# A change to a kernel

A Trainium2 kernel in Tile. Each change is traced through the code before it is run; then its result is given, and at the end why.

## The inputs

From the reference program:

~~~python
kernel_name = 'mk_conv_seq_d2_conv_nchw256_6d8f5b'
~~~

The reference program's inputs, by name, type and shape:

~~~text
x: float32 [4, 256, 64, 64]
L0_conv_wq: float32 [32, 256]
L0_conv_bq: float32 [32]
L0_conv_wk: float32 [32, 256]
L0_conv_bk: float32 [32]
L0_conv_wv: float32 [256, 256]
L0_conv_bv: float32 [256]
L0_conv_gamma: float32 [1]
L1_conv_gn1_w: float32 [256]
L1_conv_gn1_b: float32 [256]
L1_conv_f_w: float32 [96, 256]
L1_conv_f_b: float32 [96]
L1_conv_v_w: float32 [96, 256]
L1_conv_v_b: float32 [96]
L1_conv_proj_w: float32 [256, 96]
L1_conv_proj_b: float32 [256]
L1_conv_sim_alpha: float32 []
L1_conv_sim_beta: float32 []
L1_conv_ls1: float32 [256]
L1_conv_gn2_w: float32 [256]
L1_conv_gn2_b: float32 [256]
L1_conv_mlp_w1: float32 [1024, 256]
L1_conv_mlp_b1: float32 [1024]
L1_conv_mlp_w2: float32 [256, 1024]
L1_conv_mlp_b2: float32 [256]
L1_conv_ls2: float32 [256]
L1_conv_dw_w: float32 [256]
L1_conv_dw_g: float32 [256]
L1_conv_dw_b: float32 [256]
L1_conv_dw_m: float32 [256]
L1_conv_dw_v: float32 [256]
L1_conv_pw_w: float32 [256, 256]
L1_conv_pw_g: float32 [256]
L1_conv_pw_b: float32 [256]
L1_conv_pw_m: float32 [256]
L1_conv_pw_v: float32 [256]
~~~

## The kernel

This version passes the check below. Parts that the changes do not touch are left out, as marked.

~~~python
from contextlib import ExitStack
import concourse.bass as bass
import concourse.tile as tile
from concourse import mybir
from concourse.masks import make_identity
from concourse._compat import with_exitstack
F32 = mybir.dt.float32
F32R = mybir.dt.float32r
AF = mybir.ActivationFunctionType
ALU = mybir.AluOpType
AX = mybir.AxisListType
P = 128
B, C, H, W = 4, 256, 64, 64
N = H * W
KC = C // P
NB = 512
NBLK = N // NB
XT = 1024
D = 32
HEADS, HD = 4, 24
ED = HEADS * HD
HID = 4 * C
GN_EPS = 1e-5
BN_EPS = 1e-3
L2_EPS = 1e-12
RG, GRP = 4, N // NB
LEAD, SLOTS = 11, 10
SEVEN = 7
QW = NB // 2
B21, B11, B12, B22 = range(4)
PAIR = slice(B11, B12 + 1), slice(B21, B22 + 1, 3)
PC = [
    "gn1_w", "gn1_b", "gn2_w", "gn2_b", "ls1", "proj_b", "ls2", "mlp_b2",
    "dw_w", "dw_g", "dw_b", "dw_m", "dw_v", "pw_g", "pw_b", "pw_m", "pw_v",
]
PV = {"b1": 0, "f_b": 8, "bq": 9, "bk": 10, "alpha": 11, "beta": 12, "gamma": 13}
NPV = 14
K_H4, K_H64, K_BD, K_POOL = 0, 4, 68, 164
NK = 676
@with_exitstack
def attention_then_cluster_block(
    ctx: ExitStack,
    tc: tile.TileContext,
    x: bass.AP,
    wqk: bass.AP,
    wv: bass.AP,
    wfv: bass.AP,
    wproj: bass.AP,
    w1: bass.AP,
    w2: bass.AP,
    wpw: bass.AP,
    pc: bass.AP,
    pv: bass.AP,
    bv: bass.AP,
    v_b: bass.AP,
    consts: bass.AP,
    out: bass.AP,
):
    nc = tc.nc
    PSUM = bass.MemoryType.PSUM
    const = ctx.enter_context(tc.tile_pool(name="const", bufs=1))
    big = ctx.enter_context(tc.tile_pool(name="big", bufs=1))
    spool = ctx.enter_context(tc.tile_pool(name="spool", bufs=3 + SLOTS))
    swap = ctx.enter_context(tc.tile_pool(name="swap", bufs=1))
    work = ctx.enter_context(tc.tile_pool(name="work", bufs=2))
    small = ctx.enter_context(tc.tile_pool(name="small", bufs=2))
    ps_s = ctx.enter_context(tc.tile_pool(name="ps_s", bufs=2, space=PSUM))
    ps_a = ctx.enter_context(tc.tile_pool(name="ps_a", bufs=1, space=PSUM))
    ps_m = ctx.enter_context(tc.tile_pool(name="ps_m", bufs=2, space=PSUM))
    dram = ctx.enter_context(tc.tile_pool(name="dram", bufs=2, space=bass.MemoryType.DRAM))
    def everywhere(dst, rows, name):
        d = dram.tile([NB], F32, tag="row", name=f"row_{name}")
        nc.sync.dma_start(out=d.rearrange("(a b) -> a b", b=D), in_=rows)
        nc.sync.dma_start(out=dst, in_=d.partition_broadcast(P))
    def load_x(b, t, dma=nc.sync):
        xb = x[b].rearrange("(k p) h w -> p k (h w)", p=P)
        xt = spool.tile([P, KC, XT], F32, tag="s", name=f"x_{b}_{t}")
        for k in range(KC):
            dma.dma_start(out=xt[:, k, :], in_=xb[:, k, t * XT : (t + 1) * XT])
        return xt
    probe = const.tile([P, 1], F32, name="probe")
    nc.gpsimd.memset(probe, 1.0)
    behind = []
    def loaded(name, ap, shape):
        t = const.tile(shape, F32, name=name)
        behind.append(lambda: nc.sync.dma_start(out=t, in_=ap))
        return t
    xs0 = [load_x(0, 0)]
    wqk_s = const.tile([P, KC, 2, D], F32, name="wqk_s")
    for k in range(KC):
        nc.scalar.dma_start(out=wqk_s[:, k], in_=wqk[k * P : (k + 1) * P, :, :D])
    wv_s = const.tile([P, KC, C], F32, name="wv_s")
    nc.sync.dma_start(out=wv_s, in_=wv.rearrange("(k p) m -> p k m", p=P))
    bqk_s = const.tile([P, 2], F32, name="bqk_s")
# ... lines 95 to 102 left out
    pc_s = const.tile([P, KC, len(PC)], F32, name="pc_s")
    nc.gpsimd.dma_start(out=pc_s, in_=pc.rearrange("(k p) n -> p k n", p=P))
    h64 = loaded("h64", consts[:, K_H64:K_BD], [P, 64])
    pool_w = const.tile([P, 8, 32], F32, name="pool_w")
# ... lines 107 to 114 left out
    def load_mix(b):
        own_w["mix"] = swap.tile([P, KC, 2, 2 * ED + 32], F32, tag="mix", name=f"mix_{b}")
        for f in range(2):
            nc.sync.dma_start(
                out=own_w["mix"][:, :, f, 16 : 16 + 2 * ED],
                in_=wfv.rearrange("(k p) m -> p k m", p=P),
            )
    fvb = const.tile([P, 2 * ED], F32, name="fvb")
    wproj_s = const.tile([ED + 1, C], F32, name="wproj_s")
# ... lines 124 to 140 left out
    ident = const.tile([P, P], F32, name="ident")
    make_identity(nc, ident)
    ones = const.tile([P, P], F32, name="ones")
    nc.gpsimd.memset(ones, 1.0)
    avg = const.tile([P, P], F32, name="avg")
    nc.gpsimd.memset(avg, 1.0 / P)
    left = const.tile([P, P], F32, name="left")
    nc.vector.tensor_tensor(left, ident, avg, ALU.subtract)
    rank = const.tile([P, 4], F32, name="rank")
    for m in range(4):
        nc.gpsimd.memset(rank[:, m : m + 1], 4.0 - m)
    def par(name, k=None):
        i = PC.index(name)
        return pc_s[:, :, i] if k is None else pc_s[:, k, i : i + 1]
    def pvc(name, p=P, off=0):
        i = PV[name] + off
        return pv_s[:p, i : i + 1]
    def rsqrt(dst, src, eps, meanwhile=lambda: None):
        nc.vector.tensor_scalar(dst, src, eps, None, ALU.add)
        nc.scalar.activation(dst, dst, AF.Sqrt)
        meanwhile()
        nc.vector.reciprocal(dst, dst)
    dw_d = const.tile([P, KC], F32, name="dw_d")
    dw_e = const.tile([P, KC], F32, name="dw_e")
    pw_s = const.tile([P, KC], F32, name="pw_s")
    pw_e = const.tile([P, KC], F32, name="pw_e")
    lsb1 = const.tile([P, KC], F32, name="lsb1")
    ab = const.tile([P, 2], F32, name="ab")
    wf_t = const.tile([ED, C], F32, name="wf_t")
    fb_w = pv_s[:ED, PV["f_b"] : PV["f_b"] + 1].to_broadcast([ED, P])
    def load_mlp(b):
        w1_s = own_w["w1"] = swap.tile([P, KC, HID], F32, tag="w1", name=f"w1_{b}")
        w2_s = own_w["w2"] = swap.tile([P, HID // P, C], F32, tag="w2", name=f"w2_{b}")
        nc.sync.dma_start(out=w1_s, in_=w1.rearrange("(k p) m -> p k m", p=P))
        nc.sync.dma_start(out=w2_s, in_=w2.rearrange("(k p) m -> p k m", p=P))
        own_w["q"] = [
            w1_s[:, k, h * HID // 2 : (h + 1) * HID // 2] for k in range(KC) for h in range(2)
        ]
    def turn_mlp():
        _, w_cd, _, w_d = own_w["q"]
        nc.gpsimd.tensor_tensor(w_cd, w_cd, w_d, ALU.add)
        nc.gpsimd.tensor_scalar(w_d, w_d, -1.0, None, ALU.mult)
    def roots():
        for s, v in ((dw_d, "dw_v"), (pw_s, "pw_v")):
            rsqrt(s, par(v), BN_EPS)
        table(AF.Exp)
# ... lines 187 to 200 left out
    def wf():
        tps = ps_m.tile([P, NB], F32, tag="m", name="wf_p")
        for k in range(KC):
            nc.tensor.transpose(
                tps[:ED, k * P : (k + 1) * P], own_w["mix"][:, k, 0, 16 : 16 + ED], ident
            )
        nc.tensor.matmul(tps[:, C : C + ED], fb_w, ident[:ED, :ED], start=True, stop=True)
        nc.scalar.copy(wf_t, tps[:ED, :C])
        nc.scalar.copy(fvb[:, :ED], tps[:, C : C + ED])
    gab = const.tile([P, 2 * KC], F32, name="gab")
    def table(f):
        nc.scalar.activation(probe, probe, f)
    def group_norm(b, which, stats, fill, between=lambda: None, meanwhile=lambda: None):
        nm = f"{which}_{b}"
        mv = small.tile([P, 2], F32, tag="mv", name=f"mv_{nm}")
        nc.vector.bn_aggr(mv, stats.rearrange("p i s -> p (i s)"))
        ps1 = ps_a.tile([P, NB], F32, tag="a0", name=f"gnm_{nm}")
# ... lines 218 to 220 left out
        dv = small.tile([P, 2], F32, tag="dv", name=f"dv_{nm}")
# ... lines 222 to 227 left out
        ps2 = ps_a.tile([P, NB], F32, tag="a1", name=f"gnv_{nm}")
        nc.tensor.matmul(ps2[:, 0:1], avg, mv[:, 1:2], start=True, stop=True)
        rstd = small.tile([P, 1], F32, tag="rstd", name=f"rstd_{nm}")
        rsqrt(rstd, ps2[:, 0:1], GN_EPS, meanwhile)
        fill(3 if which == "gn1" else 2)
        ga = small.tile([P, KC], F32, tag="ga", name=f"ga_{nm}")
        gb = small.tile([P, KC], F32, tag="gb", name=f"gb_{nm}")
# ... lines 235 to 237 left out
    def block(tiles, k, nb):
        o = (nb % 2) * NB
        return tiles[nb // 2][:, k, o : o + NB]
    class Parts:
        pass
    def attention(b, xs, ys):
        own = {}
        stats = small.tile([P, 2 * NBLK, 6], F32, tag="stats", name=f"st1_{b}")
        cells = small.tile([P, KC, NBLK, 4], F32, tag="cells", name=f"cells_{b}")
        qs, ks, slots, mxs, accs, tops, rdens, ts = {}, {}, {}, {}, {}, {}, {}, {}
        def projected(which, i, ps):
            col = 1 if which == "k" else 0
            for k in range(KC):
                for r in range(RG):
                    nc.tensor.matmul(
                        ps[r * D : (r + 1) * D],
                        wqk_s[:, k, col],
                        block(xs, k, 4 * i + r),
                        start=(k == 0),
                        stop=(k == KC - 1),
                    )
        def halves_of(which, i, hi, lo, ps, dma=nc.sync):
            col = 1 if which == "k" else 0
            if which not in own:
                own[which] = dram.tile([NBLK // RG, P, 4, NB], F32, tag=which, name=f"{which}_{b}")
# ... lines 263 to 271 left out
        def stacked(which, nb):
            i, r = divmod(nb, RG)
            return own[which][i, r * D : (r + 1) * D].rearrange("d c n -> (d c) n")
        def staged(name, which, dma=nc.sync):
            st = spool.tile([P, 4, NB], F32R, tag="s", name=f"st_{b}_{name}")
            ps = ps_s.tile([P, 2, NB], F32, tag="s", name=f"pr_{b}_{name}")
            for j, (w, i) in enumerate(which):
                projected(w, i, ps[:, j])
            for j, (w, i) in enumerate(which):
                halves_of(w, i, st[:, 2 * j], st[:, 2 * j + 1], ps[:, j], dma)
        def halved(which, i):
            ps = ps_m.tile([P, NB], F32, tag="m", name=f"{which}p_{b}_{i}")
            two = work.tile([P, 2, NB], F32R, tag="t13", name=f"hl_{which}_{b}_{i}")
            projected(which, i, ps)
            halves_of(which, i, two[:, 0], two[:, 1], ps)
        vps = {}
        def v_half(i):
            if i == 0:
                own["v"] = big.tile([P, N // P, C], F32, tag="v", name=f"v_{b}")
            if i % 2 == 0:
                vps[0] = ps_m.tile([P, 2, C], F32, tag="m", name=f"vp_{b}_{i // 2}")
# ... lines 293 to 303 left out
        def v_pair(i):
            v_half(2 * i)
            v_half(2 * i + 1)
        def q_block(nb):
            qs[nb] = work.tile([P, NB], F32R, tag="q", name=f"q_{b}_{nb}")
            nc.sync.dma_start(out=qs[nb].bitcast(F32), in_=stacked("q", nb))
        def k_unit(u):
            g = u % GRP
            ks[u] = big.tile([P, NB], F32R, tag="k", bufs=2, name=f"k_{b}_{u}")
            nc.sync.dma_start(out=ks[u].bitcast(F32), in_=stacked("k", g))
        def begun(u):
            if u in slots:
                return
            nb, g = divmod(u, GRP)
            if u + 1 < units:
                k_unit(u + 1)
            pool, tag = {SLOTS: (swap, "w1"), SLOTS + 1: (swap, "w2")}.get(
                u % (SLOTS + 2), (spool, "s")
            )
            slots[u] = pool.tile([P, 4, 2, QW], F32, tag=tag, name=f"s_{b}_{u}")
            if g == 0:
                tops[nb] = work.tile([P, 2, NB], F32, tag="top", bufs=1, name=f"top_{b}_{nb}")
        def products(u, h):
            sc = ps_s.tile([P, 2, NB], F32, tag="s", name=f"sc_{b}_{u}_{h}")
            k_s = ks[u]
            for r in range(2):
                nc.tensor.matmul(
                    sc[:, r, :],
                    k_s[:, (2 * h + r) * P : (2 * h + r + 1) * P],
                    qs[u // GRP],
                    start=True,
                    stop=True,
                )
            return sc
        def tiles(t):
            return t.rearrange("p r (h n) -> p r h n", h=2)
        def kept(u, h, sc):
            nc.scalar.copy(slots[u][:, PAIR[h]].rearrange("p h r n -> p r h n"), tiles(sc))
        held, saved = [], {}
        def highest_of(nb, src):
            top = tiles(tops[nb])
            if nb not in saved:
                saved[nb] = src
                return
            nc.vector.tensor_tensor(top, src, top if saved[nb] is None else saved[nb], ALU.max)
            saved[nb] = None
        def caught(n):
            for f in held[:n]:
                f()
            del held[:n]
        def half(u, h, kept_only=False):
            nb, g = divmod(u, GRP)
            if h == 0:
                begun(u)
# ... lines 358 to 366 left out
            return lambda: None
        def score(u, hooks=None, later=None):
            if hooks is None:
                for h in range(2):
                    half(u, h)()
                return
            begun(u)
            nb, g = divmod(u, GRP)
            s, top = slots[u], tops[nb]
            scs = [products(u, h) for h in range(2)]
            kept(u, 0, scs[0])
            hooks.append(lambda: kept(u, 1, scs[1]))
            def tile_of(h, i):
                return s[:, PAIR[h], i]
            def top_of(i):
                return top[:, i].rearrange("p (h n) -> p h n", h=2)
            for h in range(1 if g == 0 else 0, 2):
                for i in range(2):
                    later.append(
                        lambda h=h, i=i: nc.vector.tensor_tensor(
                            top_of(i), tile_of(0, i) if g == 0 else top_of(i), tile_of(h, i), ALU.max
                        )
                    )
        def fold(nb):
            caught(len(held))
            top = tops[nb]
            nc.vector.tensor_tensor(top[:, 0], top[:, 0], top[:, 1], ALU.max)
        def turned_over(nb, tp):
            top = tops.pop(nb)
            for j in range(4):
                nc.tensor.transpose(tp[:, j, :], top[:, 0, j * P : (j + 1) * P], ident)
            return tp
        def across(nb, tag="w2", tp=None):
            if tp is None:
                tp = turned_over(nb, ps_m.tile([P, 4, P], F32, tag="m", name=f"tt_{b}_{nb}"))
            mx = small.tile([P, 4], F32, tag="mx", name=f"mx_{b}_{nb}")
            nc.vector.tensor_reduce(mx, tp, AX.X, ALU.max)
            dg = work.tile([P, 4, P], F32, tag=tag, bufs=1, name=f"dg_{b}_{nb}")
# ... lines 405 to 411 left out
        def spare():
            if "few" not in own:
                own["few"] = swap.tile([P, 7, P], F32, tag="mix", name=f"few_{b}")
                nc.gpsimd.memset(own["few"][:, :3], 0.0)
            return own["few"]
# ... lines 417 to 431 left out
        def rows(one, low, dst, name):
            nc.vector.transpose(low[:D, :D], one)
            everywhere(dst, low[:16, :D], name)
        def highest(nb):
            top = tops.pop(nb)
            low = spare()[:, nb % 2]
            steps = reduced(top[:, 0], top[:, 1], low, ALU.max, nc.scalar.copy)
            next(steps)
            yield
            next(steps)
            yield
            one = next(steps)
            mb = work.tile([P, NB], F32, tag="w2", bufs=1, name=f"mr_{b}_{nb}")
            rows(one, low, mb, f"mx_{b}_{nb}")
            yield mb
        def known(mb):
            nc.scalar.copy(own["hold"][:, 0], mb)
        def spread(nb, dg):
            if nb == 0:
                own["hold"] = ps_s.tile([P, 2, NB], F32, tag="s", name=f"hold_{b}")
            nc.tensor.matmul(
                own["hold"][:, 0], ones, dg.rearrange("p j n -> p (j n)"), start=True, stop=True
            )
        def exps(u, between=lambda: None):
            s = slots[u]
            mb = own["hold"][:, 0].rearrange("p (h n) -> p h n", h=2).unsqueeze(2)
            for j in range(2):
                sh = s[:, PAIR[j]]
                nc.vector.tensor_tensor(sh, sh, mb.to_broadcast([P, 2, 2, QW]), ALU.subtract)
                if j == 0:
                    between()
            if u % GRP < SEVEN:
                b12 = own["hold"][:, 1].rearrange("p (r n) -> p r n", r=2)
                nc.scalar.activation(b12, s[:, B12], AF.Exp)
# ... lines 466 to 469 left out
        def plus(out, x, y, op=ALU.add):
            nc.gpsimd.tensor_tensor(out, x, y, op)
        def factors(u):
            nb, g = divmod(u, GRP)
            s = slots[u]
            if g == 0:
                accs[nb] = work.tile([P, 2, 2, QW], F32, tag="acc", bufs=1, name=f"acc_{b}_{nb}")
            one, both = accs[nb][:, 0], accs[nb][:, 1]
            if g >= SEVEN:
                if g == SEVEN:
                    plus(both, both, one, ALU.subtract)
                for acc, q in ((both, B11), (one, B12), (both, B21), (one, B22)):
                    eng = nc.vector if acc is one and nb == NBLK - 1 else nc.gpsimd
                    eng.tensor_tensor(acc, acc, s[:, q], ALU.add)
                return
            b12 = own["hold"][:, 1].rearrange("p (r n) -> p r n", r=2).unsqueeze(1)
            t31[u] = work.tile([P, 2, 2, QW], F32, tag="t13", name=f"t13_{b}_{u}")
            t4s[u] = work.tile([P, 2, QW], F32, tag="t4", bufs=1, name=f"t4_{b}_{u}")
# ... lines 488 to 497 left out
        def left(g):
            v = own["v"][:, RG * g : RG * (g + 1)].rearrange("p (j r) (h n) -> p j h r n", j=2, h=2)
            return v[:, 0, 0], v[:, 1, 0], v[:, 0, 1], v[:, 1, 1]
        def sums(g):
            if "sums" not in own:
                own["sums"] = [
                    spool.tile([P, GRP, 2, P], F32, tag="s", name=f"sum{j}_{b}") for j in range(3)
# ... lines 505 to 513 left out
        def weigh(u, av, part):
            g, s = u % GRP, slots[u]
            if g >= SEVEN:
                c = part // 2
                for t in (0, 1) if part % 2 == 0 else (2, 3):
                    apart = c == 1 and g == SEVEN and t == 0
                    for h in (slice(0, 1), slice(1, 2)) if apart else (slice(0, 2),):
                        nc.tensor.matmul(
# ... lines 522 to 524 left out
                            start=False,
                            stop=(g == GRP - 1 and t == RG - 1),
                        )
                return
# ... lines 529 to 549 left out
        def gather(nb):
            acc = accs.pop(nb)
            rdens[nb] = work.tile([P, NB], F32, tag="rden", bufs=1, name=f"rden_{b}_{nb}")
            for h in range(2):
                plus(rdens[nb][:, h * QW : (h + 1) * QW], acc[:, 1 - h, 0], acc[:, 1 - h, 1])
        def evict(nb, av, i):
            if i == 0:
                ts[nb] = work.tile([P, 4, QW], F32, tag="t", bufs=1, name=f"t_{b}_{nb}")
            nc.scalar.activation(
                ts[nb][:, (slice(0, 4, 3), slice(1, 3))[i]],
                av[i].rearrange("p (h n) -> p h n", h=2),
                AF.Identity,
                scale=pvc("gamma"),
            )
        def combine(nb, eng):
            t = ts[nb]
            eng.tensor_tensor(t[:, 1], t[:, 1], t[:, 0], ALU.subtract)
            eng.tensor_tensor(t[:, 3], t[:, 1], t[:, 3], ALU.subtract)
            eng.tensor_tensor(t[:, 1], t[:, 1], t[:, 2], ALU.add)
            eng.tensor_tensor(t[:, 2], t[:, 2], t[:, 3], ALU.add)
        def complete(nb, av, c):
            t = ts[nb]
            for dst, src, op in (
                ((t[:, ::3], av[2].rearrange("p (h n) -> p h n", h=2), ALU.add),),
                (
                    (t[:, 1], av[3][:, :QW], ALU.subtract),
                    (t[:, 2], av[3][:, QW:], ALU.add),
                ),
            )[c]:
                nc.vector.scalar_tensor_tensor(dst, src, pvc("gamma"), dst, ALU.mult, op)
# ... lines 580 to 592 left out
        def over(nb):
            rden = rdens[nb].rearrange("p (h n) -> p h n", h=2).unsqueeze(2)
            return rden.to_broadcast([P, 2, 2, QW])
        def leave(nb):
            t = ts[nb].rearrange("p (h k) n -> p h k n", h=2)
            nc.gpsimd.tensor_tensor(t, t, over(nb), ALU.mult)
            if "t" not in own:
                own["t"] = dram.tile([NBLK // 2, P, KC, 2, NB], F32, tag="t", name=f"att_{b}")
        def sent(nb):
            t = ts.pop(nb)
            for k in range(KC):
                nc.sync.dma_start(out=own["t"][nb // 2][:, k, nb % 2], in_=rows_of(t, k))
        def rows_of(t, k):
            return t[:, ::3] if k == 0 else t[:, 1:3]
        def load(i):
            ys.append(load_x(b, i))
        def shift(i):
            for k in range(KC):
                nc.scalar.activation(
                    ys[i][:, k], ys[i][:, k], AF.Identity, bias=gbv[:, k : k + 1]
                )
        def back(i):
            nc.gpsimd.dma_start(
                out=ys[i], in_=own["t"][i].rearrange("p k b n -> p k (b n)"), accum_op=ALU.add
            )
        def back_one(nb):
            nc.gpsimd.dma_start(
                out=block_all(nb), in_=own["t"][nb // 2][:, :, nb % 2], accum_op=ALU.add
            )
        def block_all(nb):
            o = (nb % 2) * NB
            return ys[nb // 2][:, :, o : o + NB]
        def add_one(nb):
            t = ts.pop(nb)
            for k in range(KC):
                y = block(ys, k, nb).rearrange("p (h n) -> p h n", h=2)
                nc.vector.tensor_tensor(y, y, rows_of(t, k), ALU.add)
        def seen(nb, cs=range(KC)):
            for c in cs:
                nc.vector.bn_stats(stats[:, 2 * nb + c, :], block(ys, c, nb))
        def pooled(nb):
            o = (nb % 2) * NB
            nc.vector.tensor_reduce(
                cells[:, :, nb, :],
                ys[nb // 2][:, :, o : o + NB].rearrange("p k (h a w) -> p k a h w", h=8, a=4),
                AX.XY,
                ALU.add,
            )
        units = NBLK * GRP
        dgs, t31, t4s = {}, {}, {}
        def alone():
# ... lines 644 to 652 left out
            for g in range(4):
                for f in sums(g):
                    f()
            for u in range(GRP):
                if u == 0:
                    begun(0)
# ... lines 659 to 663 left out
                if u < 6:
                    v_pair(u + GRP)
                if u > 1:
                    next(rest, None)
# ... lines 668 to 671 left out
            tp = turned_over(0, ps_m.tile([P, 4, P], F32, tag="m", name=f"tt_{b}_0"))
            half(GRP, 0)
            v_pair(14)
            dgs["dg"] = across(0, "w2", tp)
            spread(0, dgs["dg"])
            v_pair(15)
            wf()
            half(GRP, 1)
            exps(0)
            factors(0)
        def maximum():
            dgs["dg"] = across(0, "t")
        def first():
            spread(0, dgs["dg"])
        at = {}
        todo = [(p, h) for p in range(GRP + 1, units) for h in range(2)]
        for u in range(units):
            three = u in (1, 3, 9, 11)
            for part in (0, 1, 3) if three else (0, 2) if u else (1, 3):
                if todo:
                    p, h = todo.pop(0)
                    assert p <= u + LEAD
                    at[u, part] = p, h, three or not u
        assert not todo
        def due(u, part):
            if (u, part) not in at:
                return []
            p, h, kept_only = at[u, part]
            fs = [half(p, h, kept_only)]
            if h and p % GRP == GRP - 1:
                fs.append(lambda: fold(p // GRP))
            return fs
        def weighting(next_x, fill, early, begin):
# ... lines 705 to 723 left out
            for u in range(units):
                nb, g = divmod(u, GRP)
                more = nb + 1 < NBLK
                ripe = more and nb and g == 5
                short = nb == 0 and g == 6
                if g == 0:
                    done, av = av, [
                        pool.tile([P, NB], F32, tag=tag, name=f"av{c}_{b}_{nb}")
# ... lines 732 to 734 left out
                    ]
                maxima = due(u, 0)
                if g == SEVEN:
                    evict(nb, av, 0)
                    evict(nb, av, 1)
                    if nb < NBLK - 2:
                        combine(nb, nc.gpsimd)
                    gather(nb)
                if g + 1 < GRP or more:
                    exps(u + 1)
                if g == SEVEN and nb >= NBLK - 2:
                    combine(nb, nc.vector)
                for f in maxima:
                    f()
                if nb < 2 or g == 6:
# ... lines 750 to 768 left out
                if short:
                    two = ps_s.tile([P, 2, NB], F32, tag="s", name=f"tt_{b}_{nb + 1}")
# ... lines 771 to 774 left out
                if short:
                    dgs["dg"] = across(nb + 1, "w2", tp)
                if g == GRP - 1 and not more:
                    complete(nb, av, 0)
                if u == units - 2:
                    back_one(NBLK - 2)
                maxima = due(u, 2)
                if more and nb and g == GRP - 2:
                    known(mb)
                if g + 1 < GRP or more:
                    factors(u + 1)
                if ripe:
                    next(peak)
                    mb = next(peak)
                for f in maxima:
                    f()
                if (u, 0) not in at or (u, 1) in at:
                    caught(1)
                if u in views:
# ... lines 794 to 805 left out
                weigh(u, av, 3)
                if g == 3 and nb + 2 < NBLK:
                    q_block(nb + 2)
                if g == GRP - 1 and more:
                    complete(nb, av, 0)
                tail(u)
            nb = NBLK - 1
            table(AF.Sqrt)
            two = ps_s.tile([P, 2, NB], F32, tag="s", name=f"den_{b}_{nb}")
# ... lines 815 to 825 left out
            rec = work.tile([P, P], F32, tag="top", bufs=1, name=f"rec_{b}_{nb}")
# ... lines 827 to 846 left out
        parts.factors, parts.sums = factors, [lambda g=g, i=i: sums(g)[i]() for g in range(SEVEN) for i in range(4)]
        parts.score, parts.fold, parts.q_block, parts.k_unit = score, fold, q_block, k_unit
        parts.maximum, parts.first, parts.exps, parts.half = maximum, first, exps, half
        parts.projections = [lambda i=i: v_half(i) for i in range(N // P)]
# ... lines 851 to 855 left out
    def cluster(b, ys, stats, cells, rest, fill, gelu, nxt, maxima, turn):
        pool = small.tile([P, KC, 4, 4], F32, tag="pool", bufs=1, name=f"pool_{b}")
        def pooling():
            rows = cells.rearrange("p k (r two) a -> p k r two a", two=2)
            nc.vector.tensor_tensor(pool, rows[:, :, :, 0], rows[:, :, :, 1], ALU.add)
            nc.vector.tensor_scalar(pool, pool, 1.0 / 256, None, ALU.mult)
        ga, gb = group_norm(b, "gn1", stats, fill, rest, pooling)
        xns, mix = {}, own_w["mix"]
        def norm(nb):
            xns[nb] = xn = work.tile(
                [P, KC, NB], F32, tag=("t", "acc")[nb % 2], bufs=1, name=f"xn1_{b}_{nb}"
            )
            for k in range(KC):
                dst = xn[:, k, :].rearrange("p (f h w) -> p f h w", f=2, h=8)
                src = block(ys, k, nb).rearrange("p (h f w) -> p f h w", h=8, f=2)
                a, s = ga[:, k : k + 1], gb[:, k : k + 1]
                if nb < 2 and k == 0:
                    nc.vector.tensor_scalar(dst, src, a, s, ALU.mult, ALU.add)
                else:
                    nc.scalar.activation(dst, src, AF.Identity, scale=a, bias=s)
# ... lines 876 to 879 left out
        pcen = ps_a.tile([P, NB], F32, tag="a0", name=f"pcen_{b}")
# ... lines 881 to 888 left out
        cen = small.tile([P, 2, 2, 2, 2], F32, tag="cen", bufs=1, name=f"cen_{b}")
# ... lines 890 to 898 left out
        scr = work.tile([P, 2 * NB], F32, tag="top", bufs=1, name=f"scr_{b}")
# ... lines 900 to 914 left out
        wc = ps_a.tile([P, 4, 64], F32, tag="a1", name=f"wc_{b}")
        lens = ps_a.tile([P, NB], F32, tag="a0", name=f"len_{b}")
# ... lines 917 to 931 left out
        dot_b = small.tile([P, 64], F32, tag="dotb", bufs=1, name=f"dotb_{b}")
# ... lines 933 to 935 left out
        vf = [
            spool.tile([P, 2, 4, 2 * ED], F32, tag="s", name=f"vf_{b}_{i}") for i in range(4)
        ]
        prns = [small.tile([P, 64], F32, tag="prn", name=f"prn_{b}_{f}") for f in range(2)]
        sgs = [
            work.tile([P, NB // 2], F32, tag=f"w{f}", bufs=1, name=f"sg_{b}_{f}") for f in range(2)
        ]
        sim = spool.tile([P, 8, 4, 32], F32, tag="s", name=f"sim_{b}")
        nc.gpsimd.memset(sim[:, :, :, 16:], 0.0)
        nc.gpsimd.memset(sim[:, :, :, 16:17], 1.0)
        def folded(t):
            return t.rearrange("p (q j s) -> p q j s", q=2, j=8)
        def quad(t):
            return t.rearrange("p (c m) -> p c m", m=4)
        def over_m(t):
            return t.unsqueeze(2).to_broadcast([P, 64, 4])
        def similar(f):
            sg = sgs[f]
            rsqrt(prns[f], prns[f], L2_EPS, lambda: table(AF.Gelu_apprx_tanh))
            nc.vector.tensor_tensor(quad(sg), quad(sg), over_m(prns[f]), ALU.mult)
            nc.scalar.activation(sg, sg, AF.Tanh, scale=ab[:, 0:1], bias=ab[:, 1:2])
            if f == 0:
                gelu(0)
                table(AF.Sqrt)
        def affine(f):
            nc.vector.tensor_scalar(sgs[f], sgs[f], 0.5, 0.5, ALU.mult, ALU.add)
        def largest(f):
            sg, o, best = sgs[f], oh[:, f * 256 : (f + 1) * 256], bests[f]
            nc.vector.tensor_reduce(best, quad(sg), AX.X, ALU.max)
            nc.vector.tensor_tensor(quad(o), quad(sg), over_m(best), ALU.is_equal)
            nc.vector.tensor_tensor(
                quad(o), quad(o), rank.unsqueeze(1).to_broadcast([P, 64, 4]), ALU.mult
            )
            nc.vector.tensor_reduce(best, quad(o), AX.X, ALU.max)
            nc.vector.tensor_tensor(quad(o), quad(o), over_m(best), ALU.is_equal)
        def weights(f):
            s = sim[:, :, 2 * f : 2 * f + 2, :16].rearrange("p j q s -> p q j s")
            nc.vector.tensor_tensor(
                s, folded(sgs[f]), folded(oh[:, f * 256 : (f + 1) * 256]), ALU.mult
            )
        later = {6: lambda: similar(0)}
        def count(f):
            nc.vector.tensor_reduce(
                bests[0].rearrange("p (q s) -> p q s", q=4)[:, 2 * f : 2 * f + 2],
                folded(oh[:, f * 256 : (f + 1) * 256]).rearrange("p q j s -> p q s j"),
                AX.X,
                ALU.add,
            )
        def heads(nb):
            fh, o = nb // 4, nb % 4
            f = vf[nb // 2][:, nb % 2, :, :ED]
            (nc.gpsimd if nb < NBLK - 1 else nc.vector).tensor_tensor(f, f, f, ALU.mult)
            nc.vector.tensor_reduce(
                prns[fh].rearrange("p (q j h) -> p q j h", q=2, j=8)[:, :, 2 * o : 2 * o + 2],
                f.rearrange("p (g j) (h e) -> p g j h e", g=2, h=HEADS),
                AX.X,
                ALU.add,
            )
        for nb in range(NBLK):
            fh, o = nb // 4, nb % 4
            if 1 < nb + 1 < NBLK:
                norm(nb + 1)
            if nb in later:
                later[nb]()
            xn = xns.pop(nb)
            ps = ps_s.tile([P, 2, 2, C], F32, tag="s", name=f"fv_{b}_{nb}")
            for j in range(4):
# ... lines 1003 to 1028 left out
        agg_p = ps_a.tile([P, NB], F32, tag="a0", name=f"agg_{b}")
        def summed(w, first):
            for j in range(8):
                for q in range(4):
                    nc.tensor.matmul(
                        agg_p[q * 32 : (q + 1) * 32, :ED],
                        w(j, q),
                        vf[2 * (q // 2) + j // 4][:, (j // 2) % 2, 2 * (q % 2) + j % 2, ED:],
                        start=(first and j == 0),
                        stop=(not first and j == 7),
                    )
        fill(4 if nxt else 2)
        heads(NBLK - 1)
        similar(1)
        fill(0 if nxt else 2)
# ... lines 1044 to 1057 left out
        cnt_p = ps_a.tile([P, NB], F32, tag="a1", name=f"cnt_{b}")
# ... lines 1059 to 1063 left out
        sim_t = work.tile([P, 2, NB], F32, tag="t", bufs=1, name=f"simt_{b}")
        def turned(hb):
            tp = ps_s.tile([P, 2, NB], F32, tag="s", name=f"tp_{b}_{hb}")[:, 0, :]
            for j in range(4):
                nc.tensor.transpose(
                    tp[:, j * P : (j + 1) * P],
                    sim[:, 4 * hb + j].rearrange("p q s -> p (q s)"),
                    ident,
                )
            nc.scalar.copy(sim_t[:, hb], tp)
        turned(0)
        aggt = ps_a.tile([P, NB], F32, tag="a1", name=f"aggt_{b}")
# ... lines 1076 to 1085 left out
        gp = ps_a.tile([P, NB], F32, tag="a0", name=f"gp_{b}")
# ... lines 1087 to 1093 left out
        g_s = work.tile([P, C], F32, tag="acc", bufs=1, name=f"g_{b}")
        nc.scalar.copy(g_s, gp[:, :C])
        fill(0 if nxt else 1)
        stats2 = small.tile([P, 2 * NBLK, 6], F32, tag="stats", name=f"st2_{b}")
        pieces = {}
        def seen(hb, c):
            for q in range(4):
                nc.vector.bn_stats(stats2[:, 4 * q + 2 * hb + c, :], pieces[hb, c, q])
        def products(*jobs):
# ... lines 1103 to 1111 left out
            for (hb, c, q), bank in jobs:
                y = pieces[hb, c, q] = ys[2 * (q // 2) + hb][:, c, :].rearrange(
                    "p (h f w) -> p f h w", h=16, f=2
                )[:, q % 2]
                if c == 0:
                    nc.vector.scalar_tensor_tensor(
                        y,
                        bank.rearrange("p (h w) -> p h w", h=16),
                        par("ls1", c),
                        y,
                        ALU.mult,
                        ALU.add,
                    )
                else:
                    add = work.tile(
                        [P, NB], F32, tag=f"w{(4 * hb + q) % 3}", bufs=1, name=f"cl_{b}_{hb}_{q}"
                    )
                    nc.scalar.activation(add, bank, AF.Identity, scale=par("ls1", c))
                    nc.gpsimd.tensor_tensor(
                        y, add.rearrange("p (h w) -> p h w", h=16), y, ALU.add
                    )
        def pair(hb, c, q):
            two = ps_s.tile([P, 2, NB], F32, tag="s", name=f"op_{b}_{hb}_{c}_{q}")
            return [((hb, c, q + i), two[:, i, :]) for i in range(2)]
        def single(hb, c, q):
            return (hb, c, q), ps_a.tile(
                [P, NB], F32, tag=f"a{q % 2}", name=f"op_{b}_{hb}_{c}_{q}"
            )
        products(*pair(0, 0, 0), *pair(0, 0, 2), single(0, 1, 0), single(0, 1, 1))
        seen(0, 0)
        fill(2)
        products(single(0, 1, 2), single(0, 1, 3), *pair(1, 0, 0), *pair(1, 0, 2))
        fill(2)
        products(single(1, 1, 0), single(1, 1, 1), *pair(1, 1, 2))
        seen(0, 1)
        seen(1, 0)
        seen(1, 1)
        if not nxt:
            fill(6)
            return stats2
        nxt.q_block(0)
        nxt.k_unit(0)
        fill(1)
        copies = []
        nxt.score(0, copies, maxima)
        copies.pop()()
        return stats2
    def late_block(b, y, gab):
        nb = NBLK - 1
        ob = out[b].rearrange("(k p) h w -> p k (h w)", p=P)
        held = {}
        def begin():
            held["x"] = spool.tile([P, 2, KC, NB], F32, tag="s", name=f"xl_{b}")
            held["y"] = spool.tile([P, 2, KC, NB], F32, tag="s", name=f"yl_{b}")
            for k in range(KC):
                nc.gpsimd.tensor_copy(held["y"][:, 0, k], y[k])
                nc.scalar.activation(
                    held["x"][:, 0, k],
                    y[k],
                    AF.Identity,
                    scale=gab[:, k : k + 1],
                    bias=gab[:, KC + k : KC + k + 1],
                )
            x = held["x"]
            nc.gpsimd.tensor_tensor(x[:, 1, 0], x[:, 0, 0], x[:, 0, 1], ALU.subtract)
        def hidden(j):
            return held["h", j // 4][:, j % 4]
        def first(j, k):
            if k == 0:
                if j % 4 == 0:
                    held["h", j // 4] = spool.tile([P, 4, NB], F32, tag="s", name=f"hl_{b}_{j}")
                held["p"] = ps_m.tile([P, NB], F32, tag="m", name=f"hlp_{b}_{j}")
            x = held["x"]
            nc.tensor.matmul(
                held["p"],
                own_w["w1"][:, k, j * P : (j + 1) * P],
                x[:, 1, 0] if k and j >= 4 else x[:, 0, k],
                start=(k == 0),
                stop=(k == KC - 1),
            )
            if k:
                nc.scalar.activation(hidden(j), held["p"], AF.Identity, bias=pvc("b1", P, j))
        def gelu(i):
            for j in range(4 * i, 4 * i + 4):
                nc.scalar.activation(hidden(j), hidden(j), AF.Gelu_apprx_tanh)
        def second(j, c):
            if j == 0:
                held["a", c] = ps_m.tile([P, NB], F32, tag="m", name=f"mol_{b}_{c}")
            nc.tensor.matmul(
# ... lines 1201 to 1206 left out
            if j == HID // P - 1:
                t = work.tile([P, NB], F32, tag=f"w{c}", bufs=1, name=f"tl_{b}_{c}")
# ... lines 1209 to 1220 left out
        def last(c, k):
            if k == 0:
                held["p"] = ps_m.tile([P, NB], F32, tag="m", name=f"pwl_{b}_{c}")
# ... lines 1224 to 1246 left out
    def quarters_w2():
        t = own_w["w2"]
        return t[:, :h_n, :P], t[:, h_n:, :P], t[:, :h_n, P:], t[:, h_n:, P:]
    def turn_w2(b, kept):
        a11, _, a21, a22 = quarters_w2()
        w7 = work.tile([P, h_n, P], F32, tag="rden", bufs=1, name=f"w2_7_{b}")
        nc.gpsimd.tensor_tensor(w7, a21, a11, ALU.subtract)
        s1 = work.tile([P, h_n, P], F32, tag="q", name=f"w2_1_{b}") if kept else a21
        nc.gpsimd.tensor_tensor(s1, a21, a22, ALU.subtract)
        s2 = work.tile([P, h_n, P], F32, tag="q", name=f"w2_2_{b}")
        nc.gpsimd.tensor_tensor(s2, s1, a11, ALU.subtract)
        return s1, s2, w7
    def mlp(b, ys, stats2, fill, nxt, blocks, turned, maxima):
        W_A, W_CD, W_B, W_D = own_w["q"]
# ... lines 1261 to 1263 left out
        w_bcd, w_bac, w_abcd = (
            work.tile([P, HID // 2], F32, tag=f"w{i}", bufs=1, name=f"{n}_{b}")
# ... lines 1266 to 1270 left out
        few = swap.tile([P, h_n + 3, P], F32, tag="mix", name=f"w2_3_{b}")
# ... lines 1272 to 1278 left out
        HB = NB // 2
        def norm(nb, eng):
            pairs[nb] = pr = spool.tile([P, 2, KC, NB], F32, tag="s", name=f"xn2_{b}_{nb}")
            def scaled(k):
                nc.vector.tensor_scalar(
                    pr[:, 0, k, :],
                    block(ys, k, nb),
                    ga[:, k : k + 1],
                    gb[:, k : k + 1],
                    ALU.mult,
                    ALU.add,
                )
            def parts():
                rest = factors(eng, pr[:, 0], pr[:, 1])
                scaled(0)
                if nb == 0:
                    next(rest)
                scaled(1)
                yield
                yield from rest
# ... lines 1299 to 1301 left out
        def quarters(t):
            return t[:, 0, :HB], t[:, 0, HB:], t[:, 1, :HB], t[:, 1, HB:]
        def less(zs, eng):
            eng.tensor_tensor(zs[:, 0, 1], zs[:, 1, 0], zs[:, 1, 1], ALU.subtract)
        def last(nb, beside, eng, ready=False):
            zs = pairs.pop(nb)
            if not ready:
                less(zs, eng)
            if beside:
                ps = [
                    ps_m.tile([P, NB], F32, tag="m", name=f"pw{c}_{b}_{nb}") for c in range(KC)
                ]
            else:
                two = ps_s.tile([P, 2, NB], F32, tag="s", name=f"pw_{b}_{nb}")
# ... lines 1316 to 1328 left out
        def rectified(c, o_s, src):
            nc.scalar.activation(
                o_s, src, AF.Relu, scale=pw_s[:, c : c + 1], bias=pw_e[:, c : c + 1]
            )
        def leave(nb, c, o_s):
            nc.sync.dma_start(out=ob[:, c, nb * NB : (nb + 1) * NB], in_=o_s)
        def factors(eng, src, dst):
            e, f, g, h = quarters(src)
            t2, t4, t3, _ = quarters(dst)
            yield eng.tensor_tensor(f, f, e, ALU.subtract)
            yield eng.tensor_tensor(t2, h, f, ALU.subtract)
            yield eng.tensor_tensor(t3, e, t2, ALU.subtract)
            yield eng.tensor_tensor(t4, t2, g, ALU.subtract)
        def left_factors():
            yield nc.gpsimd.tensor_tensor(pw_abcd, pw_q[1], pw_q[0], ALU.subtract)
            yield nc.gpsimd.tensor_tensor(pw_bac, pw_abcd, pw_q[3], ALU.add)
            yield nc.gpsimd.tensor_tensor(pw_bcd, pw_q[2], pw_abcd, ALU.subtract)
        for _ in norm(0, nc.vector):
            pass
        def product(out, w, j, x):
            nc.tensor.matmul(out, w[:, j * P : (j + 1) * P], x, start=True, stop=True)
        def second(nb, acc, hs, j):
            for i, c in ((0, 0), (1, 0), (1, 1), (0, 1)):
                jj = j + h_n * i
                yield nc.tensor.matmul(
                    acc[c],
                    w2_s[:, jj, c * P : (c + 1) * P],
                    hs[:, i],
                    start=(j == 0 and i == c),
                    stop=(j == h_n - 1 and i != c),
                )
# ... lines 1360 to 1363 left out
            def q(bank, half, a, t, start=False, stop=False):
                return nc.tensor.matmul(
                    bank[:, half * HB : (half + 1) * HB], a[:, j], t, start=start, stop=stop
                )
# ... lines 1368 to 1388 left out
        def early(nb, acc):
            yb = block(ys, 0, nb)
            nc.scalar.copy(quarters(pairs[nb][:, 1])[0], acc[1][:, :HB])
            nc.vector.scalar_tensor_tensor(yb, acc[0], par("ls2", 0), yb, ALU.mult, ALU.add)
        def first(nb, j, todo, slots, meanwhile=lambda: None):
            hs = work.tile([P, 2, NB], F32, tag=("t", "acc")[j % 2], bufs=1, name=f"hs_{b}_{nb}_{j}")
            def gelu(i, src):
                nc.scalar.activation(
                    src, src, AF.Gelu_apprx_tanh, bias=pvc("b1", P, j + 4 * (i > 1))
                )
            ws = [
                w[:, j * P : (j + 1) * P] for w in (W_A, w_abcd, W_CD, w_bac, w_bcd, W_B, W_D)
            ]
            seven(f"{nb}_{j}", ws, pairs[nb][:, 0], pairs[nb][:, 1], quarters(hs), gelu, todo, slots, meanwhile)
            return hs
        def pointwise(nb):
            zs = pairs.pop(nb)
            outs, spent = quarters(zs[:, 1]), quarters(zs[:, 0])
            dst = outs[0], spent[0], spent[2], outs[3]
            def done(i, src):
                c = i // 2
                rectified(c, outs[i], src)
                if i % 2 == 0:
                    leave(nb, c, zs[:, 1, c])
            ws = (pw_q[0], pw_abcd, pw_q[1], pw_bac, pw_bcd, pw_q[2], pw_q[3])
            seven(f"{nb}_pw", ws, zs[:, 1], zs[:, 0], dst, done, iter(()), (0,) * 4)
        def seven(n, ws, src, sums, dst, act, todo, slots, meanwhile=lambda: None):
# ... lines 1416 to 1419 left out
            def banks(i):
                return ps_s.tile([P, 2, NB], F32, tag="s", name=f"h{i}_{b}_{n}")
            def plus(dst, ps, term):
                nc.vector.tensor_tensor(dst, ps, term, ALU.add)
                if drips:
                    drips.pop(0)()
            def mo(i):
                for _ in range(slots[i]):
                    next(todo, None)
            def product(out, w, x):
                nc.tensor.matmul(out, w, x, start=True, stop=True)
# ... lines 1431 to 1462 left out
            def relu(c):
                nc.scalar.activation(
                    pairs[nb][:, 1, c, :],
                    block(ys, c, nb),
                    AF.Relu,
                    scale=dw_d[:, c : c + 1],
                    bias=dw_e[:, c : c + 1],
                )
            def scaled(y, term, c):
                nc.vector.scalar_tensor_tensor(y, term, par("ls2", c), y, ALU.mult, ALU.add)
            if len(acc) == KC:
                for c in range(KC):
                    scaled(block(ys, c, nb), acc[c], c)
                    relu(c)
                return
            _, _, z, w = acc
            p7, p5, p6, p4 = (t[:, i * HB : (i + 1) * HB] for t in (z, w) for i in range(2))
            own = pairs[nb][:, 1]
            d1, d2, d3, d4 = quarters(own)
            y0, y1 = block(ys, 0, nb), block(ys, 1, nb)
            nc.vector.tensor_tensor(d4, p6, d1, ALU.add)
            nc.vector.tensor_tensor(d3, p7, d4, ALU.add)
            nc.vector.tensor_tensor(d2, p5, d4, ALU.add)
            scaled(y1[:, HB:], p5, 1)
            scaled(y1[:, :HB], p4, 1)
            drips.append(lambda: scaled(y0, own[:, 0], 0))
            drips.extend([lambda: None] * 3)
            drips.append(
                lambda: scaled(
                    y1.rearrange("p (x n) -> p x n", x=2),
                    d3.unsqueeze(1).to_broadcast([P, 2, HB]),
                    1,
                )
            )
            hooks.append(lambda: relu(0))
            return lambda: relu(1)
        hooks, drips = [], []
        def hook():
            while hooks:
                hooks.pop(0)()
        def rest():
            if maxima:
                maxima.pop(0)()
        acc, todo, slots = None, iter(()), (0,) * 4
        own = ahead = iter(())
        at = {(u, 3): u for u in range(1, 7)} | {(7, 2): 7}
        if blocks < NBLK:
            at |= {(6, 1): 6, (6, 2): 7}
            del at[6, 3]
        for nb in range(blocks):
            end = nb == blocks - 1
            for j in range(4):
                if j > 1:
                    rest()
                if end and j == 3:
                    rest()
                    rest()
                pw = (lambda: last(nb - 1, True, nc.gpsimd)) if end and j == 2 else lambda: None
                hs = first(nb, j, todo, slots, pw)
                if nb == 0 and j == 0:
                    fill(N)
                if j > 1 or end:
                    rest()
                if nxt and nb:
                    for _ in range(2 if j == 0 else 1):
                        if nxt.sums:
                            nxt.sums.pop(0)()
                if j == 0:
                    if nb:
                        rectify = finish(nb - 1, acc)
                    acc = [
                        ps_a.tile([P, NB], F32, tag=f"a{c}", name=f"mo{c}_{b}_{nb}")
                        for c in range(KC)
                    ]
                    if not end:
                        acc += [
                            ps_m.tile([P, NB], F32, tag="m", name=f"mo{c}_{b}_{nb}")
                            for c in range(2, 4)
                        ]
                    elif nxt:
                        nc.sync.dma_start(
                            out=a21_s, in_=w2.rearrange("(k p) m -> p k m", p=P)[:, :h_n, P:]
                        )
                        nxt.q_block(1)
                elif j == 1:
                    assert not drips and not hooks
                    if nb:
                        rectify()
                    if not end:
                        ahead = norm(nb + 1, nc.gpsimd)
                        if nb:
                            own = factors(nc.gpsimd, pairs[nb - 1][:, 1], pairs[nb - 1][:, 0])
                        else:
                            own = left_factors()
                elif j == 2 and nb and not end:
                    pointwise(nb - 1)
                scored = nxt and (nb, j) in at
                if scored:
                    copies = []
                    nxt.score(at[nb, j], copies, maxima)
                    copies.pop()()
                if len(acc) == KC:
                    todo = second(nb, acc, hs, j)
# ... lines 1566 to 1575 left out
        if nxt:
            while maxima:
                rest()
            nxt.fold(0)
# ... lines 1580 to 1583 left out
        if nxt:
            nxt.first()
        finish(blocks - 1, acc)
        if blocks < NBLK:
            y = []
            for k in range(KC):
                y.append(work.tile([P, NB], F32, tag=f"w{k}", bufs=1, name=f"y_{b}_{k}"))
                nc.gpsimd.tensor_copy(y[k], block(ys, k, NBLK - 1))
            nc.gpsimd.tensor_copy(gab[:, :KC], ga)
            nc.gpsimd.tensor_copy(gab[:, KC:], gb)
        if nxt:
            nxt.half(GRP, 0)
            nxt.exps(0, lambda: less(pairs[blocks - 1], nc.vector))
        last(blocks - 1, bool(nxt), nc.vector, bool(nxt))
        if nxt:
            nxt.half(GRP, 1)
            nxt.factors(0)
        if blocks < NBLK:
            return late_block(b, y, gab)
    def filler(todo):
        def fill(n):
            for _ in range(min(n, len(todo))):
                todo.pop(0)()
        return fill
    with tc.manual_schedule():
# ... lines 1609 to 1611 left out
        for b in range(B):
            xs1 = []
            nxt = attention(b + 1, xs1, []) if b + 1 < B else None
            def next_x():
                if nxt:
                    xs1.append(load_x(b + 1, len(xs1)))
# ... lines 1618 to 1627 left out
            def turn():
                if nxt:
                    turn_mlp()
                turned.extend(turn_w2(b, not nxt))
            maxima = []
            stats2 = cluster(b, here.ys, stats, cells, rest, fill, gelu, nxt, maxima, turn)
            late = mlp(b, here.ys, stats2, fill, nxt, NBLK - (b == B - 2), turned, maxima)
            here = nxt
def _laid_out(i):
    import numpy as np
    f = np.float32
    def T(a):
        return np.ascontiguousarray(np.asarray(a).T)
# ... lines 1641 to 1659 left out
    cst[:ED, K_H64 : K_H64 + 64] = np.tile(np.repeat(h4, 4, axis=1), (1, 4))
# ... lines 1661 to 1681 left out
def kernel(**inputs):
# ... lines 1683 to 1686 left out
    for name, a in _laid_out(inputs).items():
        arrays[f"in_{name}"] = a
        args.append(
            nc.dram_tensor(f"in_{name}", a.shape, mybir.dt.from_np(a.dtype), kind="ExternalInput").ap()
        )
    args.append(nc.dram_tensor("out_0", (B, C, H, W), F32, kind="ExternalOutput").ap())
# ... lines 1693 to 1697 left out
~~~

## The check

Each version is built for the chip and then run in the instruction-level simulator with its race detector on. The run must end, and the outputs must be finite and agree with the reference within bounds. A version can fail by a data race, a semaphore race, a deadlock, NaN or inf, wrong values, a read of memory that it has not written, or a refusal by the build. The simulator fills memory that was never written with NaN and refuses most reads of bytes that still belong to an earlier tile. Tile gives a tile its slot at its first write; tiles of one tag take their slots in the order in which the code first writes them, while other ready work may be reordered; a deadlock over slots is found when the kernel is built. The race detector takes semaphore waits and drains, with what follows from them, as order. Queue order serves between TensorE's matmuls and transposes, except in the row-tile case below; on another engine it does not order a compute instruction's write after an earlier compute instruction's read, whatever the distance. It also counts as data races, when nothing orders them, two engines on one PSUM bank and 32-partition quadrant, reads included; two matmuls from different row tiles of one tiling mode into one bank and quadrant; and two Pool instructions in which different Q7 cores both read or both write the same 16 partitions, the cores being counted from each operand's start partition. A wait on an engine's compute instruction covers its earlier compute instructions. Most reads of SBUF or PSUM bytes last written under another tensor's name are refused, padding included.

## Change 1, to the kernel above

~~~diff
--- before.py
+++ after.py
@@ -25,6 +25,7 @@
 L2_EPS = 1e-12
 RG, GRP = 4, N // NB
 LEAD, SLOTS = 11, 10
+EARLY = 4
 SEVEN = 7
 QW = NB // 2
 B21, B11, B12, B22 = range(4)
@@ -1152,9 +1153,10 @@
         nxt.q_block(0)
         nxt.k_unit(0)
         fill(1)
-        copies = []
-        nxt.score(0, copies, maxima)
-        copies.pop()()
+        for u in range(EARLY):
+            copies = []
+            nxt.score(u, copies, maxima)
+            copies.pop()()
         return stats2
     def late_block(b, y, gab):
         nb = NBLK - 1
@@ -1505,10 +1507,7 @@
                 maxima.pop(0)()
         acc, todo, slots = None, iter(()), (0,) * 4
         own = ahead = iter(())
-        at = {(u, 3): u for u in range(1, 7)} | {(7, 2): 7}
-        if blocks < NBLK:
-            at |= {(6, 1): 6, (6, 2): 7}
-            del at[6, 3]
+        at = {(u - EARLY + 1, 3): u for u in range(EARLY, GRP)}
         for nb in range(blocks):
             end = nb == blocks - 1
             for j in range(4):
~~~

### Trace

1. The diff by hunk.
 - Hunk 1: a new integer, `EARLY = 4`. No buffer.
 - Hunk 2, end of `cluster`: `nxt.score(u, copies, maxima)` runs for u = 0..3 instead of u = 0 only. It touches `slots[u]` (pool `spool`, tag "s", or `swap` "w1"/"w2"), `ks` (pool `big`, tag "k", 2 slots), the `ps_s` banks (tag "s", 2 slots), DRAM tile `k`, `top`, and the list `maxima`.
 - Hunk 3, `mlp`: the map `at` becomes (1,3):4, (2,3):5, (3,3):6, (4,3):7. Before it was (1,3):1 to (6,3):6 and (7,2):7, with a variant for 7 blocks. It moves first writes of the `slots` tiles.

2. Coverage of units. Units 0..3 come from `range(EARLY)` and 4..7 from `at`, so all of `GRP` = 4096/512 = 8 are scored once. The largest key is (4,3), which exists for 8 blocks and also for the 7 blocks of b = 2. For b = 3, `scored = nxt and ...` is false. No unit is lost or doubled before `nxt.fold(0)`.

3. Closures. Could a lambda pick up a later u? `s, top`, `scs` and `g` are locals of each `score` call, and `h=h, i=i` are bound. `copies` is new on each trip and `copies.pop()()` runs at once. Each closure keeps its own unit.

4. PSUM. Each `score` makes two `sc` tiles of [P, 2, NB] F32 = 4 KiB, two banks each, from `ps_s` with 2 slots. `kept(u, 0, ...)` and `kept(u, 1, ...)` read them on ScalarE before the next unit's `products` in code order. Unit 1 therefore waits for unit 0's copies, which need nothing later. No cycle arises there.

5. The k tiles. `begun(u)` calls `k_unit(u + 1)`; `ks[u + 2]` takes the slot of `ks[u]` after `products(u, ...)`. Two slots suffice. For u = 3 it reads `stacked("k", 4)`, where `divmod(4, RG)` gives i = 1, so the second half of the DRAM tile `k` must have been written before that code. Previously this point reached only `k_unit(1)`, i = 0. The lines that fill the todo list, and where k's second group is projected, are left out. Only `parts.projections`, with `v_half`, is printed, so this stays undecided.

6. The spool slots. `spool` has `bufs=3 + SLOTS` = 13 slots of tag "s". `begun` uses `u % (SLOTS + 2)`; for u = 0..7 the result is 0..7, never 10 or 11, so all eight units of the next batch take a spool slot. They are read by `exps`, `factors` and `weigh` in or around `weighting`, after this `mlp`, so none is released within the block loop.

7. Other holders of tag "s" during `mlp`: the `ys` tiles (4, each carrying two blocks), `xs1` (up to 4 until the projections end, closed by `fill(N)` at nb 0, j 0), the `pairs` tiles (one per block), and three `sum{j}` tiles. The sums are popped from nb = 1 by `nxt.sums.pop(0)()`: two at j = 0, one at each other j. They serve the next attention and stay held.

8. Does this count fit the passing code? `ys[i]` ends with `rectify()`, at j = 1 two blocks after its first block's trip. `pairs[nb - 1]` ends with `pointwise(nb - 1)` at j = 2, while `norm(nb + 1)` starts at j = 1.
 - (5,3): ys[2], ys[3] = 2; units 0..5 = 6; sums 3; pairs 5 and 6 = 2. Total 13.
 - (6,3): ys 1, units 7, sums 3, pairs 2. Total 13.
 - (7,2): `last(6, ...)` releases a pair; ys 1, units 8, sums 3, pairs 1. Total 13.
 The passing code meets the 13 slots exactly, which explains one unit per block: roughly one unit enters for each ys half given up.

9. The new version, end of `cluster` and nb = 0. ys 4, xs1 up to 4, units 0..3 = 4, `xn2_0` = 1: total up to 13 before `fill(N)`. After `fill(N)` the xs1 tiles go and `xn2_1` enters: 4 + 4 + 2 = 10. This part fits, provided `vf` and `sim` of `cluster` are released, which happens after `summed` and `turned`, before `score` in the code.

10. nb = 1, j = 1 and 2. ys: ys[0] carries blocks 0 and 1, and block 1's `finish` comes at (2,0) with `rectify()` at (2,1); so all 4 are held. Units 4; sums up to 3; pairs 0, 1, and 2 from `norm(2, nc.gpsimd)`. Total up to 14 until `pointwise(0)` has ended. Where the generator `ahead` is drawn is left out, so the exact instant is not settled.

11. (1,3). `nxt.score(4, ...)` first writes `slots[4]`, through `kept(4, 0, ...)`, a ScalarE copy. Held: ys 4, units 0..3 = 4, sums 3 (five pops have run by then: 2 + 1 + 1 + 1; the lines that write each sum are partly left out), pairs 1 and 2 = 2. That is 13 already, and unit 4 would be the 14th.

12. Can anything be released before that write? ys[0] goes only after `relu` of block 1, ScalarE instructions written at (2,0)/(2,1), later on the same engine. `pairs[1]` goes after `pointwise(1)` at (2,2). Units and sums go in the next attention. Everything sits inside `tc.manual_schedule()`, and the Trainium skill states ScalarE's queue is strict FIFO in its PSUM page: the copy waits for a slot whose release needs a later ScalarE instruction.

13. Does reordering save it? Suppose unit 4's copy were placed after `relu(1)` of block 1. Later keys tighten further: (2,3): ys 3, units 6, sums 3, pairs 2 = 14. (3,3): ys 3, units 7, sums 3, pairs 2 = 15. (4,3): ys 2, units 8, sums 3, pairs 2 = 15. Even if a sum tile were first written late, by (3,3) more than ten pops have run. Between (3,3) and the next blocks each `xn2` tile is needed to retire a ys tile, so the shortage repeats rather than draining.

14. Remaining places. `maxima` is longer at the start (14 closures against 2), yet `while maxima: rest()` empties it before `nxt.fold(0)`; values are unaffected by the drain rate. `xn2_7` is still needed while eight units are held, with no swap slot since "w1"/"w2" hold the MLP weights.

15. Weighing. The slot shortage at (1,3), 14 wanted of 13, is met on every ordering the printed lines allow, and its repeats at (2,3) to (4,3) make it robust; a slot cycle is found when the kernel is built. The early read of k's second group would only show in the simulator and is unseen. Forecast: a deadlock over `spool` slots.

Verdict before the run: it deadlocks (chance of passing: 5 in 100).

### Result

The version deadlocked.

~~~text
DeadlockException: Deadlock detected!
Tile s_1_4_4255 (needed by I-4262, InstTensorCopy from kernel.py::342) is waiting for a slot of tag 's' of pool 'spool' (bufs=13); all of that tag's slots are held by s_1_0_3793, s_1_1_3805, s_1_2_3816, s_1_3_3827, sum0_1_4091, sum1_1_4092, sum2_1_4093, x_0_0_2857, x_0_1_2900, x_0_2_2929, x_0_3_2967, xn2_0_1_3973, xn2_0_2_4144.
Tile hp_0_2_0_4270 (needed by I-4271, InstMatmult from kernel.py::1432) is waiting for a slot of tag 's' of pool 'ps_s' (bufs=2); all of that tag's slots are held by sc_1_4_0_4256, sc_1_4_1_4259.
If the tiles on a line above must be live at the same time, raise bufs= for their tag or give some of them another tag.
  line 1692, in kernel: with tile.TileContext(nc) as tc:
~~~

## Trying a fix

Step 11 found it: s_1_4 is the 14th tile for 13 slots, held by s_1_0 to s_1_3, three sums, x_0_0 to x_0_3, xn2_0_1 and xn2_0_2. The new `at` asks at (1,3); (4,3) has room. Step 5's early k read is deferred too.

~~~diff
--- before.py
+++ after.py
@@ -317,5 +317,7 @@
                 return
             nb, g = divmod(u, GRP)
-            if u + 1 < units:
+            if u == EARLY:
+                k_unit(u)
+            if u + 1 < units and u + 1 != EARLY:
                 k_unit(u + 1)
             pool, tag = {SLOTS: (swap, "w1"), SLOTS + 1: (swap, "w2")}.get(
@@ -1508,5 +1510,8 @@
         acc, todo, slots = None, iter(()), (0,) * 4
         own = ahead = iter(())
-        at = {(u - EARLY + 1, 3): u for u in range(EARLY, GRP)}
+        at = {(u, 3): u for u in range(EARLY, 7)} | {(7, 2): 7}
+        if blocks < NBLK:
+            at |= {(6, 1): 6, (6, 2): 7}
+            del at[6, 3]
         for nb in range(blocks):
             end = nb == blocks - 1
~~~

Units 0 to 3 stay early. At (2,1) and (3,1) the count is 4 units, 3 sums, 3 ys and at most 3 pairs, which is 13; at (4,3) it is 5 + 3 + 2 + 2 = 12, as in the passing kernel from there on. Block 1 has no spare slot, but xn2_0_2 already got its slot in the failed build. `k_unit(4)` now follows `fill(N)`. The main risk is hidden ordering in left-out lines or a fault visible only in simulation. Chance of passing: 76 in 100.

The patched version passed the check.

The run confirms that four early units fit once units 4 to 7 return to their old keys; it was not run on a chip. The patch cures the slot fault and gives up the change's earlier places for those four. The `k_unit` hunk guesses at left-out lines, was not tested alone and is not proven. It gives up the prefetch of `k_unit(4)` in `begun(3)` for each attention, the one built by `alone` included.

## Why change 1 failed

A tile's first write needs a slot that can be released without it; here the next release is written in block 2, after the write at (1,3). The cycle closes through PSUM as well: the tiles of unit 4's `products` fill `ps_s` until `kept` copies them out, so block 2's first products cannot start. Before the change, one unit per block kept block 1 within `bufs`.

On a chip. The build stops while the instructions are being ordered, so no program exists and nothing reaches a chip.

The trace in hindsight. Step 11 decided it, and step 12 supplied the release that comes too late. Step 12 left out the second half of the cycle, the two `sc` tiles of unit 4 that stop `hp_0_2_0`. Steps 10 and 11 leaned on left-out lines for when `ahead` is drawn and when each sum is written; the message settles that all three sums and `xn2_0_2` were held. Step 8 went too far in taking its 13s as the reason for one unit per block: they are the counts of blocks 5 to 7, the passing code's count at (1,3) is 4 ys, 2 units, 3 sums and 2 pairs, which is 11, and the patched version scores units 1 to 3 early and passes. Step 6 is wrong that the units are read by `exps` and `factors` only after this `mlp`: `mlp` itself calls `nxt.exps(0, ...)` and `nxt.factors(0)`, but after the block loop, so its count stands. Step 5's doubt about `k_unit(4)` inside `cluster` stays open: the first build stopped before any simulation, and the patched version calls it only from `begun(4)`, which in `mlp` comes after `fill(N)`.

To carry over. When first writes of tiles on a shared tag are moved earlier, count all holders of that tag at each new write against `bufs`, and check whether the next release depends on that write: by data, by the order of an engine's queue, or, as here, through a slot of another pool that the blocked copy keeps from being released.
